# A change to a kernel

A Trainium2 kernel in raw Bass. Each change is traced through the code before it is run; then its result is given, and at the end why.

## The inputs

From the reference program:

~~~python
kernel_name = 'mk_sandwich_d1_jaxref_r8_f3b1ac'
~~~

The reference program's inputs, by name, type and shape:

~~~text
L0_attn_hidden_states: float32 [2, 512, 512]
L0_attn_in_proj_w: float32 [10304, 512]
L0_attn_conv_weight: float32 [6144, 4]
L0_attn_conv_bias: float32 [6144]
L0_attn_dt_bias: float32 [64]
L0_attn_A_log: float32 [64]
L0_attn_D: float32 [64]
L0_attn_norm_weight: float32 [4096]
L0_attn_out_proj_w: float32 [512, 4096]
L0_ffn_gate_q: int32 [1792, 512]
L0_ffn_gate_s: float32 [1792, 4]
L0_ffn_up_q: int32 [1792, 512]
L0_ffn_up_s: float32 [1792, 4]
L0_ffn_down_q: int32 [512, 1792]
L0_ffn_down_s: float32 [512, 14]
~~~

## The kernel

This version passes the check below. Parts that the changes do not touch are left out, as marked.

~~~python
from contextlib import ExitStack
import concourse.bass as bass
from concourse import mybir
F32 = mybir.dt.float32
F32R = mybir.dt.float32r
I32 = mybir.dt.int32
ALU = mybir.AluOpType
ACT = mybir.ActivationFunctionType
P = 128
DM = 512
NB, L = 2, 512
T = NB * L
NH, HD, NS = 64, 64, 128
NG = 8
HG = NH // NG
Q = 128
NC = L // Q
NT = T // Q
KT = DM // P
GW = HG * HD
CT = GW // P
NTILE = 2 + 2 * CT
NCONV = 2 + CT
TAPS = 4
NPAR = NCONV * (TAPS + 1) + 2 * CT
PD, PNW = NCONV * (TAPS + 1), NCONV * (TAPS + 1) + CT
FI = 1792
FT = FI // P
EPS = 1e-5
NU = NB * NG
DT, WE, CUM, DEC = range(4)
TILES = [(True, 0), (True, 1), (True, 2), (False, 0), (True, 3), (True, 4), (True, 5), (False, 1), (False, 2), (False, 3)]
BANKS = [0, 1, 2, 0, 1, 2, 0, 1, 2, 1]
ACC_SLOTS = [k % 2 if conv else None for conv, k in TILES]
ALL_CONV = 7
SLOTS = [([0], [1]), ([2, 3], [4]), ([5], [6, 7]), ([8], [9])]
SPLIT_AT = [1, 1, 2, 2, 3, 3, 4, 4, 5, 5]
AFTER = 2 * NC - 1
def tiles_in_part(p, rounds):
    return [r - p for r in rounds if 0 <= r - p < NT]
def tiles_up_to(n, conv):
    return sum(k == conv for k, _ in TILES[:n])
def last_user(n, same):
    back = [m for m in range(n) if same[m] == same[n]]
    return (back[-1], 0) if back else (max(m for m in range(NTILE) if same[m] == same[n]), 1)
def mixer_and_ffn(nc, x, win, wdt, wo, parg, hpar, consts, gu_q, gu_s, dn_q, dn_s, out):
    cum_dram = nc.dram_tensor("cum_dram", [NH, T], F32, kind="Internal").ap()
    ecum_dram = nc.dram_tensor("ecum_dram", [NH, T], F32, kind="Internal").ap()
    cum_rows = cum_dram.rearrange("(g h) (t i) -> g t h i", g=NG, t=NT)
    ecum_rows = ecum_dram.rearrange("(g k s) (t i) -> g t s k i", g=NG, k=CT, t=NT)
    with ExitStack() as ctx:
        def sem(name):
            return ctx.enter_context(nc.semaphore(name))
        def sb(name, shape, dt, scope=ctx):
            return scope.enter_context(nc.sbuf_tensor(name, shape, dt))
        xT_hi = sb("xT_hi", [P, KT, T], F32R)
        xT_lo = sb("xT_lo", [P, KT, T], F32R)
        oacc = sb("oacc", [P, NT, DM], F32)
# ... lines 59 to 65 left out
        ident, tri, mask4, ones = (con[:, i, :] for i in range(4))
# ... lines 67 to 70 left out
        wo_hi = sb("wo_hi", [P, CT, DM], F32R, mix)
        wo_lo = sb("wo_lo", [P, CT, DM], F32R, mix)
# ... lines 73 to 84 left out
        ysq = sb("ysq", [P, CT * Q], F32, mix)
        zbuf = sb("zbuf", [P, CT, Q], F32, mix)
        z_hi = sb("z_hi", [P, CT, Q], F32R, mix)
        z_lo = sb("z_lo", [P, CT, Q], F32R, mix)
# ... lines 89 to 95 left out
        rms = sb("rms", [P, 2], F32, mix)
# ... lines 97 to 107 left out
        bank = [ctx.enter_context(nc.psum_tensor(f"bank{i}", [P, DM], F32)) for i in range(8)]
        B_OP, B_XT, B_S, B_YD, B_YO = bank[3:8]
# ... lines 110 to 119 left out
        normed, xtp, xt_hi_done, xt_lo_done = (sem(n) for n in ("normed", "xtp", "xt_hi_done", "xt_lo_done"))
        wdt_split, dt_mm, pre_pe, pre_act, pre_dve = (
            sem(n) for n in ("wdt_split", "dt_mm", "pre_pe", "pre_act", "pre_dve"))
        ip_done, tap0, taps, th_done, xc_done = (sem(n) for n in ("ip_done", "tap0", "taps", "th_done", "xc_done"))
# ... lines 124 to 127 left out
        st_done, xt_done, yd_done, yo_done, dh_done, ssq_done, op_done = (
            sem(n) for n in ("st_done", "xt_done", "yd_done", "yo_done", "dh_done", "ssq_done", "op_done"))
        diff_done, e_done, sq_done, z_hi_done = sem("diff_done"), sem("e_done"), sem("sq_done"), sem("z_hi_done")
        sm_done, bt_done, xdt_done, m_done, yl_done, t1_done, y_done, h_done, z_lo_done = (
            sem(n) for n in ("sm_done", "bt_done", "xdt_done", "m_done", "yl_done", "t1_done", "y_done",
                             "h_done", "z_lo_done"))
        ms_done, oacc_done = sem("ms_done"), sem("oacc_done")
        dx_done, xw_done, hd_done, z_done, ysum_half, ysum, r_done = (
            sem(n) for n in ("dx_done", "xw_done", "hd_done", "z_done", "ysum_half", "ysum", "r_done"))
# ... lines 137 to 145 left out
        def wait(eng, s, n):
            if not isinstance(n, int) or n > 0:
                eng.wait_ge(s, n)
        def groups(eng, body):
            body(0)
            with eng.Fori(1, NG - 1) as g:
                body(g)
            body(NG - 1)
        def pairs(eng, body):
            body(0)
            with eng.Fori(1, FT // 2 - 1) as j:
                body(j)
            body(FT // 2 - 1)
        def following(b, c, u, more):
            return (b, c + 1, u) if c < NC - 1 else (1 - b, 0, u + 1) if more else None
        def half(i):
            return slice(i % 2 * DM, (i % 2 + 1) * DM)
        def x2_bank(t):
            return B_XT if t < NC else bank[6 + t % 2]
        def last_group(g):
            return isinstance(g, int) and g == NG - 1
        def steps(g):
            for b in range(NB):
                for c in range(NC):
                    more = not (b == NB - 1 and last_group(g))
                    yield b, c, g * NB + b, (g * NB + b) * NC + c, more, (g + b), 1 - b
        def wait_tile_read(eng, n, u):
            if TILES[n][0]:
                wait(eng, taps, u * NCONV + tiles_up_to(n + 1, True))
            else:
                wait(eng, xc_done, u * NTILE + n + 1)
        def cumb_loads(u, c):
            return u * (NC // 2) + c // 2 + 1
        def ecum_loads(u, c):
            return u + 1 if c == 2 else u * 2 + (c + 1) // 2
        def wait_y(eng, u, q, c):
            if c == 0:
                eng.wait_ge(yl_done, q + 1)
            else:
                eng.wait_ge(y_done, u * (NC - 1) + c)
# ... lines 186 to 197 left out
        def _(sp):
# ... lines 199 to 205 left out
            def load_w(g, n):
                wait(sp, w_hi_done, g * NTILE + n - 1)
                wait(sp, w_lo_done, g * NTILE + n - 1)
                sp.dma_start(w_raw[:, n % 2, :], win[g, :, n, :]).then_inc(s_raw[n % 2], 16)
            def load_wo(g):
                wait(sp, wo_lo_done, g)
                sp.dma_start(wo_raw[:], wo[g]).then_inc(s_woraw, 16)
            def load_cum(g, b, c, u, q):
                t = b * NC + c
                wait(sp, yd_done, q - 1)
                sp.dma_start(cumb[:, c % 2, :, :], cum_rows[g, t].unsqueeze(0).broadcast_to([P, HG, Q])
                             ).then_inc(s_cumb[c % 2], 16)
            def load_ecum(g, b, c, u):
                t = b * NC + c
                if c > 0:
                    wait(sp, y_done, u * (NC - 1) + (0, 0, -1, 1)[c])
                    for par_ in range(2):
                        sp.dma_start(ecum[par_ * HD:(par_ + 1) * HD, c % 2, :, :],
                                     ecum_rows[g, t, par_].unsqueeze(0).broadcast_to([HD, CT, Q])
                                     ).then_inc(s_ecum[c % 2], 16)
# ... lines 226 to 240 left out
            def body(g):
                for b, c, u, q, more, gn, bn in steps(g):
# ... lines 243 to 255 left out
                    elif st == 1:
                        sp.wait_ge(wo_lo_done, NG)
                        for t in range(4):
                            load_x(t)
                    elif st == NC:
                        sp.wait_ge(ip_done, NU * NTILE)
                        load_f(0)
            def load_x(t):
                wait(sp, x2tp, t - 3)
                sp.dma_start(xin[:, t % 4, :], x[t * P:(t + 1) * P, :]).then_inc(s_xin[t % 4], 16)
            def load_f(i):
                wait(sp, f_lo_done, i)
                sp.dma_start(f_q[:], gu_q[i]).then_inc(s_fq, 16)
                sp.dma_start(f_s[:], gu_s[i].unsqueeze(0).broadcast_to([P, 2 * DM])).then_inc(s_fs, 16)
            def load_down(i):
                wait(sp, f_lo_done, FT + max(i - 1, 0))
                w = half(i)
                sp.dma_start(f_q[:, w], dn_q[i]).then_inc(s_down[i % 2], 16)
                sp.dma_start(f_s[:, w], dn_s[i].unsqueeze(0).broadcast_to([P, DM])).then_inc(s_down[i % 2], 16)
            groups(sp, body)
            for t in range(4, NT):
                load_x(t)
            with sp.Fori(1, FT) as i:
                load_f(i)
            for i in range(FT):
                load_down(i)
            for t in range(NT):
                sp.wait_ge(y_out[t % 2], t // 2 + 1)
                sp.dma_start(out[t * P:(t + 1) * P, :], oacc[:, t, :]).then_inc(s_out, 16)
            sp.wait_ge(s_out, 16 * NT)
        @block.tensor
        def _(pe):
            def split_product(o, l_hi, l_lo, r_hi, r_lo, first, final):
                nc.tensor.matmul(o, l_hi, r_hi, start=first, stop=False)
                nc.tensor.matmul(o, l_hi, r_lo, start=False, stop=False)
                return nc.tensor.matmul(o, l_lo, r_hi, start=False, stop=final)
            def project(g, b, n, u):
                k0 = u * NTILE + n
                wait(pe, w_hi_done, g * NTILE + n + 1)
                wait(pe, w_lo_done, g * NTILE + n + 1)
                m, back = last_user(n, BANKS)
                wait_tile_read(pe, m, u - back)
                s = slice(b * L, (b + 1) * L)
                for k in range(KT):
                    last = split_product(bank[BANKS[n]][:], w_hi[:, n, k, :], w_lo[:, n, k, :],
                                         xT_hi[:, k, s], xT_lo[:, k, s], k == 0, k == KT - 1)
                last.then_inc(ip_done, 1)
            def transpose_x(t):
                pe.wait_ge(normed, t + 1)
                wait(pe, xt_lo_done, t - 3)
                for k in range(KT):
                    last = nc.tensor.transpose(bank[4 + t % 4][:, k * P:(k + 1) * P], oacc[:, t, k * P:(k + 1) * P], ident)
                last.then_inc(xtp, 1)
            def dt_product(b):
                pe.wait_ge(xt_lo_done, (b + 1) * NC)
                s = slice(b * L, (b + 1) * L)
                for k in range(KT):
                    last = split_product(bank[3 + b][:], z_hi[:, k, :], z_lo[:, k, :], xT_hi[:, k, s], xT_lo[:, k, s],
                                         k == 0, k == KT - 1)
                last.then_inc(dt_mm, 1)
# ... lines 316 to 326 left out
            def by_tokens(src, o):
                for t in range(NT):
                    last = nc.tensor.transpose(o[:, t * NH:(t + 1) * NH], src[:, t * P:(t + 1) * P], ident[0:NH, 0:NH])
                last.then_inc(pre_pe, 1)
            pe.wait_ge(pre_dve, 6)
            by_tokens(a_h, bank[6])
            pe.wait_ge(pre_dve, 7)
            nc.tensor.matmul(bank[7][:], tri, a_tok, start=True, stop=True).then_inc(pre_pe, 1)
            nc.tensor.matmul(bank[4][:], ones, a_tok, start=True, stop=True).then_inc(pre_pe, 1)
            project(0, 0, 3, 0)
            pe.wait_ge(pre_dve, 8)
# ... lines 338 to 341 left out
            by_tokens(dt_h, bank[3])
            for n in range(4, NTILE - 1):
                project(0, 0, n, 0)
            def sum_squares(q):
                pe.wait_ge(ysum, q + 1)
                wait(pe, oacc_done, q)
                nc.tensor.matmul(B_OP[:, 0:1], ysq[:, 0:Q], ones[:, 0:1], start=True, stop=True).then_inc(ssq_done, 1)
            def out_project(g, q, changes):
                pe.wait_ge(z_hi_done, q + 1)
                pe.wait_ge(z_lo_done, q + 1)
                pe.wait_ge(wo_hi_done, g + 1)
                pe.wait_ge(wo_lo_done, g + 1)
                pe.wait_ge(h_done, changes)
                for k in range(CT):
                    last = split_product(B_OP[:], z_hi[:, k, :], z_lo[:, k, :], wo_hi[:, k, :], wo_lo[:, k, :],
                                         k == 0, k == CT - 1)
                last.then_inc(op_done, 1)
            def by_token(b, c, u, q):
                s = slice(c * Q, (c + 1) * Q)
                pe.wait_ge(xc_done, u * NTILE + ALL_CONV)
                wait(pe, sm_done, q)
                wait(pe, bt_done, q)
                nc.tensor.matmul(B_S[:, 0:Q], xc[:, b, 0, s], xc[:, b, 1, s], start=True, stop=True)
                nc.tensor.transpose(B_S[:, Q:2 * Q], xc[:, b, 0, s], ident).then_inc(st_done, 1)
                wait(pe, xdt_done, q)
                if more_x2 := tiles_in_part(3, [c + NC - 3] if isinstance(u, int) and u == NU - 1 else []):
                    pe.wait_ge(xt_lo_done, NT + more_x2[0] + 1)
                for k in range(CT):
                    last = nc.tensor.transpose(B_XT[:, k * P:(k + 1) * P], xc[:, b, 2 + k, s], ident)
                last.then_inc(xt_done, 1)
            by_token(0, 0, 0, 0)
            project(0, 0, NTILE - 1, 0)
            def body(g):
                for b, c, u, q, more, gn, bn in steps(g):
                    first = isinstance(q, int) and q == 0
                    if not first:
                        sum_squares(q - 1)
                    pe.wait_ge(m_done, q + 1)
                    pe.wait_ge(xdt_done, q + 1)
                    wait(pe, yl_done, q)
                    for h in range(HG):
# ... lines 383 to 386 left out
                    if c > 0:
                        pe.wait_ge(h_done, nd)
                        wait(pe, t1_done, nd - 1)
                        for k in range(CT):
# ... lines 391 to 394 left out
                    if c < NC - 1:
                        pe.wait_ge(xw_done, nd + 1)
                        pe.wait_ge(bt_done, q + 1)
                        wait(pe, ms_done, q)
                        nc.tensor.matmul(B_OP[:], btok[:], xw[:].rearrange("p h d -> p (h d)"),
                                         start=True, stop=True).then_inc(dh_done, 1)
                    if nxt := following(b, c, u, more):
                        by_token(*nxt, q + 1)
                    for n in SLOTS[c][0] if more else []:
                        project(gn, bn, n, u + 1)
                    if last_group(g):
                        for t in tiles_in_part(3, [b * NC + c - 1]):
                            transpose_x2(t, min(q + 2, NU * NC))
                    if not first:
                        if c == NC - 1:
                            pe.wait_ge(ms_done, q)
                        out_project(g if b or c else g - 1, q - 1, u * (NC - 1) + min(c + 1, NC - 1))
                    for n in SLOTS[c][1] if more else []:
                        project(gn, bn, n, u + 1)
            def transpose_x2(t, steps_used):
                pe.wait_ge(x2n_done, t + 1)
                if t < NC:
                    pe.wait_ge(xdt_done, steps_used)
                else:
                    pe.wait_ge(xt_lo_done, NT + t - 1)
                for k in range(KT):
                    last = nc.tensor.transpose(x2_bank(t)[:, k * P:(k + 1) * P], xin[:, t % 4, k * P:(k + 1) * P],
                                               ident)
                last.then_inc(x2tp, 1)
            groups(pe, body)
            sum_squares(NU * NC - 1)
            pe.wait_ge(ms_done, NU * NC)
            out_project(NG - 1, NU * NC - 1, NU * (NC - 1))
            pe.wait_ge(xt_lo_done, NT + NC)
            def pair(j):
                for r in range(2):
                    i = j * 2 + r
                    pe.wait_ge(f_hi_done, i + 1)
                    pe.wait_ge(f_lo_done, i + 1)
                    for b in range(NB):
                        if isinstance(i, int) and i == 0 and b == 1:
                            for t in range(NC, NT):
                                transpose_x2(t, NU * NC)
                            pe.wait_ge(xt_lo_done, 2 * NT)
                        wait(pe, hbuf_done, (i - 2) * NB + b + 1)
                        s = slice(b * L, (b + 1) * L)
                        for m, s_mm in ((0, g_mm), (1, u_mm)):
                            for k in range(KT):
                                w = slice(m * DM + k * P, m * DM + (k + 1) * P)
                                last = split_product(bank[4 * r + 2 * b + m][:], f_hi[:, r, w], f_lo[:, r, w],
                                                     xT_hi[:, k, s], xT_lo[:, k, s], k == 0, k == KT - 1)
                            last.then_inc(s_mm, 1)
            pairs(pe, pair)
            def down(i, t):
                tok = slice(t * P, (t + 1) * P)
                return split_product(bank[t][:], h_hi[:, i, tok], h_lo[:, i, tok], f_hi[:, i % 2, 0:DM],
                                     f_lo[:, i % 2, 0:DM], i == 0, i == FT - 1)
            def wait_down(i):
                pe.wait_ge(h_hi_done, (i + 1) * NB)
                pe.wait_ge(h_lo_done, (i + 1) * NB)
                pe.wait_ge(f_hi_done, FT + i + 1)
                pe.wait_ge(f_lo_done, FT + i + 1)
# ... lines 457 to 469 left out
        def _(act):
            act.wait_ge(s_wdt, 16)
            nc.scalar.activation(z_hi[:], wdt_raw, ACT.Copy).then_inc(wdt_split, 1)
            def split_w(g, n):
                if isinstance(g, int) and g == 0:
                    act.wait_ge(s_raw[n] if n < 2 else s_first[n - 2], 16)
                    src = first_raw[n]
                else:
                    act.wait_ge(s_raw[n % 2], ((g - 1) * (NTILE // 2) + n // 2 + 2) * 16)
                    src = w_raw[:, n % 2, :]
                wait(act, ip_done, ((g - 1) * NB + 1) * NTILE + n + 1)
                nc.scalar.activation(w_hi[:, n, :, :].rearrange("p k c -> p (k c)"), src, ACT.Copy).then_inc(w_hi_done, 1)
# ... lines 482 to 503 left out
            def second_pass(n, u):
                if TILES[n][0]:
                    act.wait_ge(taps, u * NCONV + tiles_up_to(n + 1, True))
                    wait(act, xc_done, u * NTILE + n)
                    nc.scalar.activation(th[:], acc[:, TILES[n][1] % 2, :], ACT.Tanh, scale=0.5).then_inc(th_done, 1)
# ... lines 509 to 517 left out
            def slot(tiles, b, u):
                for n in tiles:
                    if n > 0:
                        second_pass(n - 1, u)
                    first_pass(n, b, u)
# ... lines 523 to 532 left out
            def scale_wo(g):
                act.wait_ge(cpar_done, g * NB + 1)
                act.wait_ge(s_woraw, (g + 1) * 16)
                for k in range(CT):
                    nc.scalar.activation(wo_raw[:, k, :], wo_raw[:, k, :], ACT.Copy,
                                         scale=cpar[:, 0, PNW + k:PNW + k + 1]).then_inc(wo_scaled, 1)
            def decays(b, c, u, q):
                act.wait_ge(s_cumb[c % 2], cumb_loads(u, c) * 16)
                act.wait_ge(cur_done, u + 1)
                for h in range(HG):
                    last = nc.scalar.activation(cumb[:, c % 2, h, :], cumb[:, c % 2, h, :], ACT.Relu, scale=-1.0,
                                                bias=cur[:, b, CUM, c, h:h + 1])
                last.then_inc(diff_done, 1)
                act.wait_ge(diff_done, q + 1)
                nc.scalar.activation(cumb[:, c % 2, :, :], cumb[:, c % 2, :, :], ACT.Exp, scale=-1.0).then_inc(e_done, 1)
# ... lines 548 to 552 left out
            def body(g):
                for b, c, u, q, more, gn, bn in steps(g):
# ... lines 555 to 573 left out
                    if b == 0 and c == 0:
                        wait(act, op_done, q)
                        act.wait_ge(wo_scaled, (g + 1) * CT)
                        nc.scalar.activation(wo_hi[:], wo_raw[:], ACT.Copy).then_inc(wo_hi_done, 1)
                    if not more and c == 1:
                        split_f(0, 0)
            def copy_x2(t):
                act.wait_ge(x2tp, t + 1)
                nc.scalar.activation(xT_hi[:, :, t * P:(t + 1) * P], x2_bank(t)[:].rearrange("p (k i) -> p k i", k=KT),
                                     ACT.Copy).then_inc(xt_hi_done, 1)
            def split_f(i, slot_):
                act.wait_ge(f_w, i + 1)
                wait(act, u_mm, (i - 1) * NB)
                nc.scalar.activation(f_hi[:, slot_, :], f_s[:], ACT.Copy).then_inc(f_hi_done, 1)
            def split_down(i):
                act.wait_ge(f_w, FT + i + 1)
                if i > 1:
                    act.wait_ge(dn_mm, i - 1)
                else:
                    act.wait_ge(u_mm, (FT + i - 1) * NB)
                nc.scalar.activation(f_hi[:, i % 2, 0:DM], f_s[:, half(i)], ACT.Copy).then_inc(f_hi_done, 1)
            groups(act, body)
            for t in range(NC, NT):
                copy_x2(t)
            def pair(j):
                for r in range(2):
                    i = j * 2 + r
                    if isinstance(i, int) and i == FT - 1:
                        split_down(0)
                    else:
                        split_f(i + 1, 1 - r)
                    for b in range(NB):
                        act.wait_ge(g_mm, i * NB + b + 1)
                        wait(act, g_silu, (i - 1) * NB + b + 1)
                        nc.scalar.activation(f_th[:, b, :], bank[4 * r + 2 * b][:], ACT.Tanh, scale=0.5).then_inc(g_th, 1)
                    for b in range(NB):
                        act.wait_ge(hbuf_done, i * NB + b + 1)
                        nc.scalar.activation(h_hi[:, i, b * L:(b + 1) * L], f_th[:, 2 + b, :], ACT.Copy
                                             ).then_inc(h_hi_done, 1)
# ... lines 613 to 621 left out
        def _(pool):
            nc.gpsimd.memset(mhalf[:], -0.5).then_inc(const_set, 1)
            pool.wait_ge(const_set, 1)
            def power(k):
                pool.wait_ge(var_eps, k + 1)
                nc.gpsimd.tensor_tensor(ln_rs[:, k:k + 1], ln_ve[:, k:k + 1], mhalf[:], ALU.pow).then_inc(rstd, 1)
            def split_w(g, n):
                pool.wait_ge(w_hi_done, g * NTILE + n + 1)
                src = first_raw[n] if isinstance(g, int) and g == 0 else w_raw[:, n % 2, :]
                nc.gpsimd.tensor_tensor(w_lo[:, n, :, :].rearrange("p k c -> p (k c)"), src,
                                        w_hi[:, n, :, :].rearrange("p k c -> p (k c)").bitcast(F32), ALU.subtract
                                        ).then_inc(w_lo_done, 1)
# ... lines 634 to 640 left out
            def over(table, b, c):
                return cur[:, b, table, c, :].unsqueeze(2).broadcast_to([P, HG, HD])
            def skip_term(b, c, u, q):
                pool.wait_ge(xc_done, u * NTILE + ALL_CONV)
                pool.wait_ge(cpar_done, u + 1)
                wait(pool, sq_done, q)
                wait(pool, z_done, q)
                nc.gpsimd.tensor_tensor(ybuf[:], xc[:, b, 2:2 + CT, c * Q:(c + 1) * Q],
                                        cpar[:, b, PD:PD + CT].unsqueeze(2).broadcast_to([P, CT, Q]), ALU.mult
                                        ).then_inc(dx_done, 1)
            def state_terms(b, c, u, q):
                nd = u * (NC - 1) + c
                pool.wait_ge(cur_done, u + 1)
                if c < NC - 1:
                    pool.wait_ge(xdt_done, q + 1)
                    wait(pool, dh_done, nd)
                    nc.gpsimd.tensor_tensor(xw[:], xdt[:], over(WE, b, c), ALU.mult).then_inc(xw_done, 1)
                    if c > 0:
                        pool.wait_ge(h_done, nd)
                        nc.gpsimd.tensor_tensor(hdec[:], hst[:], over(DEC, b, c), ALU.mult).then_inc(hd_done, 1)
            def root(q):
                pool.wait_ge(ms_done, q + 1)
                wait(pool, oacc_done, q)
                nc.gpsimd.tensor_tensor(rms[:, 1:2], rms[:, 0:1], mhalf[:], ALU.pow).then_inc(r_done, 1)
            state_terms(0, 0, 0, 0)
            pool.wait_ge(w_lo_done, NTILE)
            skip_term(0, 0, 0, 0)
            def body(g):
                for b, c, u, q, more, gn, bn in steps(g):
                    if not (isinstance(q, int) and q == 0):
                        root(q - 1)
                    wait_y(pool, u, q, c)
                    pool.wait_ge(xc_done, (u + 1) * NTILE)
                    wait(pool, z_hi_done, q)
                    wait(pool, z_lo_done, q)
                    nc.gpsimd.tensor_tensor(zbuf[:], ybuf[:], gate[:, b, :, c * Q:(c + 1) * Q], ALU.mult
                                            ).then_inc(z_done, 1)
                    nxt = following(b, c, u, more)
                    if nxt:
                        state_terms(*nxt, q + 1)
                    pool.wait_ge(sq_done, q + 1)
                    nc.gpsimd.tensor_tensor(ysq[:, 0:2 * Q], ysq[:, 0:2 * Q], ysq[:, 2 * Q:4 * Q], ALU.add
                                            ).then_inc(ysum_half, 1)
                    pool.wait_ge(ysum_half, q + 1)
                    nc.gpsimd.tensor_tensor(ysq[:, 0:Q], ysq[:, 0:Q], ysq[:, Q:2 * Q], ALU.add).then_inc(ysum, 1)
                    if nxt:
                        skip_term(*nxt, q + 1)
                    pool.wait_ge(z_hi_done, q + 1)
                    wait(pool, op_done, q)
                    nc.gpsimd.tensor_tensor(z_lo[:], zbuf[:], z_hi[:].bitcast(F32), ALU.subtract).then_inc(z_lo_done, 1)
                    if b == 0 and c == 0:
                        pool.wait_ge(wo_hi_done, g + 1)
                        nc.gpsimd.tensor_tensor(wo_lo[:], wo_raw[:], wo_hi[:].bitcast(F32), ALU.subtract
                                                ).then_inc(wo_lo_done, 1)
# ... lines 695 to 702 left out
            def powers_x2(r):
                for p in (1, 0):
                    for t in tiles_in_part(p, [r]):
                        power(NT + 2 * t + p)
            def split_f(k, slot_, src):
                w = src.stop - src.start
                pool.wait_ge(f_hi_done, k + 1)
                nc.gpsimd.tensor_tensor(f_lo[:, slot_, 0:w], f_s[:, src], f_hi[:, slot_, 0:w].bitcast(F32), ALU.subtract
                                        ).then_inc(f_lo_done, 1)
            def add_residual(t):
                pool.wait_ge(fin_n, t + 1)
                nc.gpsimd.tensor_tensor(oacc[:, t, :], oacc[:, t, :], f_th[:, 0, :], ALU.add).then_inc(y_out[0], 1)
            groups(pool, body)
            root(NU * NC - 1)
            for r in range(AFTER, NT + 1):
                powers_x2(r)
            with pool.Fori(0, FT // 2 - 1) as j:
                for r in range(2):
                    split_f(j * 2 + r + 1, 1 - r, slice(0, 2 * DM))
            split_f(FT - 1, 1, slice(0, 2 * DM))
            for i in range(FT):
                split_f(FT + i, i % 2, half(i))
            for t in range(NT):
# ... lines 726 to 729 left out
        def _(dve):
            def moments(k, src):
                nc.vector.bn_stats(ln_st[:, k, :], src).then_inc(stats, 1)
                dve.wait_ge(stats, k + 1)
                nc.vector.bn_aggr(ln_mv[:, k, :], ln_st[:, k, :]).then_inc(aggr, 1)
                dve.wait_ge(aggr, k + 1)
                nc.vector.tensor_scalar(ln_ve[:, k:k + 1], ln_mv[:, k, 1:2], EPS, None, ALU.add).then_inc(var_eps, 1)
            def normalize(k, dst, src):
                dve.wait_ge(rstd, k + 1)
                return nc.vector.tensor_scalar(dst, src, ln_mv[:, k, 0:1], ln_rs[:, k:k + 1], ALU.subtract, ALU.mult)
# ... lines 740 to 784 left out
            def second_use(n, b, u):
                conv, k = TILES[n]
                if conv:
                    dve.wait_ge(th_done, u * NTILE + n + 1)
                    wait(dve, dx_done, (u - 1) * NC)
                    wait(dve, yd_done, (u - 1) * NC)
                    wait(dve, yo_done, (u - 1) * (NC - 1))
                    nc.vector.scalar_tensor_tensor(out=xc[:, b, k, :], in0=th[:], scalar=1.0, in1=acc[:, k % 2, :],
                                                   op0=ALU.add, op1=ALU.mult).then_inc(xc_done, 1)
            def slot(tiles, b, u, before_last=None):
                for n in tiles:
                    if n > 0:
                        second_use(n - 1, b, u)
                    if before_last and n == tiles[-1]:
                        before_last()
                    first_use(n, b, u)
# ... lines 801 to 830 left out
            def by_unit(table, b):
                return tab[:, b::NB, table, :, :].rearrange("p g c h -> p c g h")
            def by_token(flat, b):
                return flat[:, b * (DM // 2):(b + 1) * (DM // 2)].rearrange("p (c g h) -> p c g h", c=NC, h=HG)
# ... lines 835 to 858 left out
            dve.wait_ge(pre_act, 7)
            nc.vector.tensor_scalar(ecum_h, ecum_h, 0.5, None, ALU.mult).then_inc(pre_dve, 1)
            slot([4], 0, 0)
            dve.wait_ge(pre_dve, 15)
            copy_params(0, 0, 0)
            nc.vector.memset(oacc[:, NT - 1, :], 0.0).then_inc(pre_step, 1)
            slot(range(5, ALL_CONV + 1), 0, 0)
            dve.wait_ge(pre_step, 4)
            def mean_square(q):
                dve.wait_ge(ssq_done, q + 1)
                wait(dve, r_done, q)
                nc.vector.tensor_scalar(rms[:, 0:1], B_OP[:, 0:1], 1.0 / GW, EPS, ALU.mult, ALU.add
                                        ).then_inc(ms_done, 1)
            def gather_out(g, t, q):
                dve.wait_ge(op_done, q + 1)
                dve.wait_ge(r_done, q + 1)
                if isinstance(g, int) and g == 0:
                    nc.vector.tensor_scalar(oacc[:, t, :], B_OP[:], rms[:, 1:2], None, ALU.mult).then_inc(oacc_done, 1)
                else:
                    nc.vector.scalar_tensor_tensor(out=oacc[:, t, :], in0=B_OP[:], scalar=rms[:, 1:2], in1=oacc[:, t, :],
                                                   op0=ALU.mult, op1=ALU.add).then_inc(oacc_done, 1)
            def matrix(b, c, u, q):
                nd = u * (NC - 1) + c
                dve.wait_ge(st_done, q + 1)
                wait(dve, dh_done, nd)
                nc.vector.tensor_tensor(smask[:], B_S[:, 0:Q], mask4, ALU.mult).then_inc(sm_done, 1)
                nc.vector.tensor_copy(btok[:], B_S[:, Q:2 * Q]).then_inc(bt_done, 1)
                dve.wait_ge(xt_done, q + 1)
                wait(dve, yd_done, q)
                wait(dve, xw_done, nd)
                dve.wait_ge(cur_done, u + 1)
                nc.vector.tensor_tensor(xdt[:], B_XT[:].rearrange("p (h d) -> p h d", h=HG),
                                        cur[:, b, DT, c, :].unsqueeze(2).broadcast_to([P, HG, HD]), ALU.mult
                                        ).then_inc(xdt_done, 1)
                dve.wait_ge(e_done, q + 1)
                dve.wait_ge(sm_done, q + 1)
                nc.vector.tensor_tensor(cumb[:, c % 2, :, :], cumb[:, c % 2, :, :], smask[:].unsqueeze(1).broadcast_to([P, HG, Q]), ALU.mult
                                        ).then_inc(m_done, 1)
            matrix(0, 0, 0, 0)
            slot(range(ALL_CONV + 1, NTILE), 0, 0)
            def body(g):
                for b, c, u, q, more, gn, bn in steps(g):
# ... lines 901 to 906 left out
                    if c > 0:
                        dve.wait_ge(yo_done, nd)
                        dve.wait_ge(s_ecum[c % 2], ecum_loads(u, c) * 32)
                        nc.vector.tensor_tensor(ecum[:, c % 2, :, :], B_YO[:].rearrange("p (k i) -> p k i", k=CT),
                                                ecum[:, c % 2, :, :], ALU.mult).then_inc(t1_done, 1)
                        dve.wait_ge(yl_done, q + 1)
                        dve.wait_ge(t1_done, nd)
                        nc.vector.tensor_tensor(ybuf[:], ybuf[:], ecum[:, c % 2, :, :], ALU.add).then_inc(y_done, 1)
                    if c < NC - 1:
                        dve.wait_ge(dh_done, nd + 1)
                        hflat = hst[:].rearrange("p h d -> p (h d)")
                        if c == 0:
                            wait(dve, yo_done, u * (NC - 1))
                            nc.vector.tensor_copy(hflat, B_OP[:]).then_inc(h_done, 1)
                        else:
                            dve.wait_ge(hd_done, u * (NC - 2) + c)
                            nc.vector.tensor_tensor(hflat, B_OP[:], hdec[:].rearrange("p h d -> p (h d)"), ALU.add
                                                    ).then_inc(h_done, 1)
                    if nxt := following(b, c, u, more):
                        matrix(*nxt, q + 1)
# ... lines 927 to 929 left out
                        dve.wait_ge(s_scr, 32)
                    slot(SLOTS[c][0] if more else [], bn, u + 1)
                    if last_group(g):
                        for p in (3, 2, 1):
                            for t in tiles_in_part(p, [b * NC + c - 1]):
                                x2_part(p, t)
                    if not first:
                        gather_out(g if b or c else g - 1, (b * NC + c - 1) % NT, q - 1)
                    if last_group(g):
                        for t in tiles_in_part(0, [b * NC + c - 1]):
                            x2_part(0, t)
                    if more:
                        slot(SLOTS[c][1], bn, u + 1, lambda: mean_square(q))
                    else:
                        mean_square(q)
                        if c == 1:
                            dequant(0)
            def x2_part(p, t):
                k = NT + 2 * t
                if p == 0:
                    dve.wait_ge(oacc_done, NU * NC - NT + t + 1)
                    moments(k, oacc[:, t, :])
                elif p == 1:
                    normalize(k, oacc[:, t, :], oacc[:, t, :]).then_inc(ln1, 1)
                    dve.wait_ge(ln1, t + 1)
                    dve.wait_ge(s_xin[t % 4], (t // 4 + 1) * 16)
                    nc.vector.tensor_tensor(oacc[:, t, :], oacc[:, t, :], xin[:, t % 4, :], ALU.add).then_inc(x2_done, 1)
                    dve.wait_ge(x2_done, t + 1)
                    moments(k + 1, oacc[:, t, :])
                elif p == 2:
                    normalize(k + 1, xin[:, t % 4, :], oacc[:, t, :]).then_inc(x2n_done, 1)
                else:
                    dve.wait_ge(xt_hi_done, NT + t + 1)
                    sl = slice(t * P, (t + 1) * P)
                    nc.vector.tensor_tensor(xT_lo[:, :, sl], x2_bank(t)[:].rearrange("p (k i) -> p k i", k=KT),
                                            xT_hi[:, :, sl].bitcast(F32), ALU.subtract).then_inc(xt_lo_done, 1)
            def dequant(i):
                dve.wait_ge(s_fq, (i + 1) * 16)
                dve.wait_ge(s_fs, (i + 1) * 16)
                nc.vector.tensor_tensor(f_s[:], f_q[:], f_s[:], ALU.mult).then_inc(f_w, 1)
            def dequant_down(i):
                dve.wait_ge(s_down[i % 2], (i // 2 + 1) * 32)
                nc.vector.scalar_tensor_tensor(out=f_s[:, half(i)], in0=f_q[:, half(i)], scalar=0.5, in1=f_s[:, half(i)],
                                               op0=ALU.mult, op1=ALU.mult).then_inc(f_w, 1)
            groups(dve, body)
            gather_out(NG - 1, NT - 1, NU * NC - 1)
            for r in range(AFTER, NT + 3):
                for p in (3, 2, 1, 0):
                    for t in tiles_in_part(p, [r]):
                        x2_part(p, t)
            def pair(j):
                for r in range(2):
                    i = j * 2 + r
                    if isinstance(i, int) and i == FT - 1:
                        dequant_down(0)
                    else:
                        dequant(i + 1)
                    for b in range(NB):
                        n = i * NB + b
                        hb = f_th[:, 2 + b, :]
                        dve.wait_ge(g_th, n + 1)
                        wait(dve, h_hi_done, (i - 1) * NB + b + 1)
                        wait(dve, h_lo_done, (i - 1) * NB + b + 1)
                        nc.vector.scalar_tensor_tensor(out=hb, in0=f_th[:, b, :], scalar=1.0,
                                                       in1=bank[4 * r + 2 * b][:], op0=ALU.add, op1=ALU.mult
                                                       ).then_inc(g_silu, 1)
                        dve.wait_ge(u_mm, n + 1)
                        dve.wait_ge(g_silu, n + 1)
                        nc.vector.tensor_tensor(hb, bank[4 * r + 2 * b + 1][:], hb, ALU.mult).then_inc(hbuf_done, 1)
                        dve.wait_ge(h_hi_done, n + 1)
                        hs = (slice(None), i, slice(b * L, (b + 1) * L))
                        nc.vector.tensor_tensor(h_lo[hs], hb, h_hi[hs].bitcast(F32), ALU.subtract).then_inc(h_lo_done, 1)
# ... lines 1002 to 1004 left out
            def shift(t):
                k = 3 * NT + t
                dve.wait_ge(rstd, k + 1)
                nc.vector.scalar_tensor_tensor(out=ln_sh[:, t:t + 1], in0=ln_mv[:, k, 0:1], scalar=-1.0, in1=ln_rs[:, k:k + 1],
                                               op0=ALU.mult, op1=ALU.mult).then_inc(shift_done, 1)
            def add_residual(t):
                dve.wait_ge(fin_n, t + 1)
                nc.vector.tensor_tensor(oacc[:, t, :], oacc[:, t, :], f_th[:, 1, :], ALU.add).then_inc(y_out[1], 1)
# ... lines 1013 to 1027 left out
    def tiles(rows, n):
        return rows.reshape(NG, n, P, KT, P).transpose(0, 4, 1, 3, 2)
# ... lines 1030 to 1038 left out
    def by_partition(v, n):
        return v.reshape(NG, n, P, -1).transpose(2, 0, 1, 3).reshape(P, NG, -1)
# ... lines 1041 to 1062 left out
def kernel(**inputs):
# ... lines 1064 to 1068 left out
    for name, v in lay_out({k: np.asarray(v) for k, v in inputs.items()}).items():
        v = np.ascontiguousarray(v)
        arrays[f"in_{name}"] = v
        args[name] = nc.dram_tensor(f"in_{name}", v.shape, mybir.dt.from_np(v.dtype), kind="ExternalInput").ap()
    out = nc.dram_tensor("out_0", (T, DM), F32, kind="ExternalOutput").ap()
# ... lines 1074 to 1077 left out
~~~

## The check

Each version is built for the chip and then run in the instruction-level simulator with its race detector on. The run must end, and the outputs must be finite and agree with the reference within bounds. A version can fail by a data race, a semaphore race, a deadlock, NaN or inf, wrong values, a read of memory that it has not written, or a refusal by the build. The simulator fills memory that was never written with NaN and refuses most reads of bytes that still belong to an earlier tile. The race detector takes semaphore waits and drains, with what follows from them, as order. Queue order serves between TensorE's matmuls and transposes, except in the row-tile case below; on another engine it does not order a compute instruction's write after an earlier compute instruction's read, whatever the distance. It also counts as data races, when nothing orders them, two engines on one PSUM bank and 32-partition quadrant, reads included; two matmuls from different row tiles of one tiling mode into one bank and quadrant; and two Pool instructions in which different Q7 cores both read or both write the same 16 partitions, the cores being counted from each operand's start partition. A wait on an engine's compute instruction covers its earlier compute instructions. Most reads of SBUF or PSUM bytes last written under another tensor's name are refused, padding included.

## Change 1, to the kernel above

~~~diff
--- before.py
+++ after.py
@@ -160,6 +160,10 @@
             return (b, c + 1, u) if c < NC - 1 else (1 - b, 0, u + 1) if more else None
         def half(i):
             return slice(i % 2 * DM, (i % 2 + 1) * DM)
+        def in_last_unit(q):
+            return isinstance(q, int) and q >= (NU - 1) * NC
+        def ssq_bank(q):
+            return bank[0] if in_last_unit(q) else B_OP
         def x2_bank(t):
             return B_XT if t < NC else bank[6 + t % 2]
         def last_group(g):
@@ -274,8 +278,10 @@
                 sp.dma_start(f_s[:, w], dn_s[i].unsqueeze(0).broadcast_to([P, DM])).then_inc(s_down[i % 2], 16)
             groups(sp, body)
             for t in range(4, NT):
+                if t == 6:
+                    load_f(1)
                 load_x(t)
-            with sp.Fori(1, FT) as i:
+            with sp.Fori(2, FT) as i:
                 load_f(i)
             for i in range(FT):
                 load_down(i)
@@ -342,10 +348,12 @@
             by_tokens(dt_h, bank[3])
             for n in range(4, NTILE - 1):
                 project(0, 0, n, 0)
-            def sum_squares(q):
+            def sum_squares(q, changes):
                 pe.wait_ge(ysum, q + 1)
-                wait(pe, oacc_done, q)
-                nc.tensor.matmul(B_OP[:, 0:1], ysq[:, 0:Q], ones[:, 0:1], start=True, stop=True).then_inc(ssq_done, 1)
+                if not in_last_unit(q):
+                    wait(pe, oacc_done, q)
+                    pe.wait_ge(h_done, changes)
+                nc.tensor.matmul(ssq_bank(q)[:, 0:1], ysq[:, 0:Q], ones[:, 0:1], start=True, stop=True).then_inc(ssq_done, 1)
             def out_project(g, q, changes):
                 pe.wait_ge(z_hi_done, q + 1)
                 pe.wait_ge(z_lo_done, q + 1)
@@ -375,7 +383,7 @@
                 for b, c, u, q, more, gn, bn in steps(g):
                     first = isinstance(q, int) and q == 0
                     if not first:
-                        sum_squares(q - 1)
+                        sum_squares(q - 1, u * (NC - 1) + c)
                     pe.wait_ge(m_done, q + 1)
                     pe.wait_ge(xdt_done, q + 1)
                     wait(pe, yl_done, q)
@@ -395,7 +403,10 @@
                     if c < NC - 1:
                         pe.wait_ge(xw_done, nd + 1)
                         pe.wait_ge(bt_done, q + 1)
-                        wait(pe, ms_done, q)
+                        if in_last_unit(q) and c > 0:
+                            pe.wait_ge(oacc_done, q - 1)
+                        else:
+                            wait(pe, ms_done, q)
                         nc.tensor.matmul(B_OP[:], btok[:], xw[:].rearrange("p h d -> p (h d)"),
                                          start=True, stop=True).then_inc(dh_done, 1)
                     if nxt := following(b, c, u, more):
@@ -406,7 +417,7 @@
                         for t in tiles_in_part(3, [b * NC + c - 1]):
                             transpose_x2(t, min(q + 2, NU * NC))
                     if not first:
-                        if c == NC - 1:
+                        if c == NC - 1 and more:
                             pe.wait_ge(ms_done, q)
                         out_project(g if b or c else g - 1, q - 1, u * (NC - 1) + min(c + 1, NC - 1))
                     for n in SLOTS[c][1] if more else []:
@@ -422,10 +433,13 @@
                                                ident)
                 last.then_inc(x2tp, 1)
             groups(pe, body)
-            sum_squares(NU * NC - 1)
+            sum_squares(NU * NC - 1, NU * (NC - 1))
+            transpose_x2(NC, NU * NC)
+            pe.wait_ge(oacc_done, NU * NC - 1)
+            out_project(NG - 1, NU * NC - 1, NU * (NC - 1))
+            transpose_x2(NC + 1, NU * NC)
+            pe.wait_ge(xt_lo_done, NT + NC)
             pe.wait_ge(ms_done, NU * NC)
-            out_project(NG - 1, NU * NC - 1, NU * (NC - 1))
-            pe.wait_ge(xt_lo_done, NT + NC)
             def pair(j):
                 for r in range(2):
                     i = j * 2 + r
@@ -433,7 +447,7 @@
                     pe.wait_ge(f_lo_done, i + 1)
                     for b in range(NB):
                         if isinstance(i, int) and i == 0 and b == 1:
-                            for t in range(NC, NT):
+                            for t in range(NC + 2, NT):
                                 transpose_x2(t, NU * NC)
                             pe.wait_ge(xt_lo_done, 2 * NT)
                         wait(pe, hbuf_done, (i - 2) * NB + b + 1)
@@ -593,6 +607,7 @@
                     act.wait_ge(u_mm, (FT + i - 1) * NB)
                 nc.scalar.activation(f_hi[:, i % 2, 0:DM], f_s[:, half(i)], ACT.Copy).then_inc(f_hi_done, 1)
             groups(act, body)
+            split_f(1, 1)
             for t in range(NC, NT):
                 copy_x2(t)
             def pair(j):
@@ -600,7 +615,7 @@
                     i = j * 2 + r
                     if isinstance(i, int) and i == FT - 1:
                         split_down(0)
-                    else:
+                    elif not (isinstance(i, int) and i == 0):
                         split_f(i + 1, 1 - r)
                     for b in range(NB):
                         act.wait_ge(g_mm, i * NB + b + 1)
@@ -676,14 +691,13 @@
                     nc.gpsimd.tensor_tensor(zbuf[:], ybuf[:], gate[:, b, :, c * Q:(c + 1) * Q], ALU.mult
                                             ).then_inc(z_done, 1)
                     nxt = following(b, c, u, more)
-                    if nxt:
-                        state_terms(*nxt, q + 1)
                     pool.wait_ge(sq_done, q + 1)
                     nc.gpsimd.tensor_tensor(ysq[:, 0:2 * Q], ysq[:, 0:2 * Q], ysq[:, 2 * Q:4 * Q], ALU.add
                                             ).then_inc(ysum_half, 1)
                     pool.wait_ge(ysum_half, q + 1)
                     nc.gpsimd.tensor_tensor(ysq[:, 0:Q], ysq[:, 0:Q], ysq[:, Q:2 * Q], ALU.add).then_inc(ysum, 1)
                     if nxt:
+                        state_terms(*nxt, q + 1)
                         skip_term(*nxt, q + 1)
                     pool.wait_ge(z_hi_done, q + 1)
                     wait(pool, op_done, q)
@@ -714,12 +728,12 @@
                 nc.gpsimd.tensor_tensor(oacc[:, t, :], oacc[:, t, :], f_th[:, 0, :], ALU.add).then_inc(y_out[0], 1)
             groups(pool, body)
             root(NU * NC - 1)
+            split_f(1, 1, slice(0, 2 * DM))
             for r in range(AFTER, NT + 1):
                 powers_x2(r)
-            with pool.Fori(0, FT // 2 - 1) as j:
+            with pool.Fori(1, FT // 2) as j:
                 for r in range(2):
-                    split_f(j * 2 + r + 1, 1 - r, slice(0, 2 * DM))
-            split_f(FT - 1, 1, slice(0, 2 * DM))
+                    split_f(j * 2 + r, r, slice(0, 2 * DM))
             for i in range(FT):
                 split_f(FT + i, i % 2, half(i))
             for t in range(NT):
@@ -867,7 +881,7 @@
             def mean_square(q):
                 dve.wait_ge(ssq_done, q + 1)
                 wait(dve, r_done, q)
-                nc.vector.tensor_scalar(rms[:, 0:1], B_OP[:, 0:1], 1.0 / GW, EPS, ALU.mult, ALU.add
+                nc.vector.tensor_scalar(rms[:, 0:1], ssq_bank(q)[:, 0:1], 1.0 / GW, EPS, ALU.mult, ALU.add
                                         ).then_inc(ms_done, 1)
             def gather_out(g, t, q):
                 dve.wait_ge(op_done, q + 1)
@@ -930,20 +944,22 @@
                         dve.wait_ge(s_scr, 32)
                     slot(SLOTS[c][0] if more else [], bn, u + 1)
                     if last_group(g):
-                        for p in (3, 2, 1):
+                        for p in (3, 2):
                             for t in tiles_in_part(p, [b * NC + c - 1]):
                                 x2_part(p, t)
                     if not first:
                         gather_out(g if b or c else g - 1, (b * NC + c - 1) % NT, q - 1)
                     if last_group(g):
+                        for t in tiles_in_part(1, [b * NC + c - 1]):
+                            x2_part(1, t)
+                        if not more:
+                            mean_square(q)
                         for t in tiles_in_part(0, [b * NC + c - 1]):
                             x2_part(0, t)
                     if more:
                         slot(SLOTS[c][1], bn, u + 1, lambda: mean_square(q))
-                    else:
-                        mean_square(q)
-                        if c == 1:
-                            dequant(0)
+                    elif c == 1:
+                        dequant(0)
             def x2_part(p, t):
                 k = NT + 2 * t
                 if p == 0:
@@ -972,17 +988,24 @@
                 nc.vector.scalar_tensor_tensor(out=f_s[:, half(i)], in0=f_q[:, half(i)], scalar=0.5, in1=f_s[:, half(i)],
                                                op0=ALU.mult, op1=ALU.mult).then_inc(f_w, 1)
             groups(dve, body)
+            dequant(1)
+            x2_part(2, NT - 3)
+            x2_part(1, NT - 2)
             gather_out(NG - 1, NT - 1, NU * NC - 1)
-            for r in range(AFTER, NT + 3):
-                for p in (3, 2, 1, 0):
-                    for t in tiles_in_part(p, [r]):
-                        x2_part(p, t)
+            x2_part(0, NT - 1)
+            x2_part(3, NT - 4)
+            x2_part(2, NT - 2)
+            x2_part(1, NT - 1)
+            x2_part(3, NT - 3)
+            x2_part(2, NT - 1)
+            x2_part(3, NT - 2)
+            x2_part(3, NT - 1)
             def pair(j):
                 for r in range(2):
                     i = j * 2 + r
                     if isinstance(i, int) and i == FT - 1:
                         dequant_down(0)
-                    else:
+                    elif not (isinstance(i, int) and i == 0):
                         dequant(i + 1)
                     for b in range(NB):
                         n = i * NB + b
~~~

### Trace

1. The hunks, in order.
 - Helpers `in_last_unit` (an integer q ≥ 60) and `ssq_bank` (bank 0, else B_OP = bank 3).
 - SP: `load_f(1)` goes before `load_x(6)`; its Fori starts at 2.
 - `sum_squares`: in the last unit it uses bank 0 and waits on neither `oacc_done` nor `h_done`; elsewhere it gains an `h_done` wait.
 - State matmul into B_OP: in the last unit with c > 0 it waits `oacc_done` ≥ q-1 in place of `ms_done` ≥ q.
 - `out_project` at c == 3: the `ms_done` wait now applies only where `more` holds.
 - PE tail: transposes 4 and 5 surround the last `out_project`, which waits `oacc_done` ≥ 63.
 - ACT, Pool and DVE: weight block 1 is split before the pair loop.
 - Pool: `state_terms` moves after `ysum`.
 - DVE: `mean_square` reads `ssq_bank(q)`; x2 part 1 moves after `gather_out`; the tail is unrolled.

2. Constants: NC = 4, NT = 8, NU = 16, NTILE = 10, FT = 14. The last unit is u = 15, b = 1, q = 60..63, all in `body(NG - 1)` with an integer g. Inside the Fori q is no integer, so B_OP is chosen on both PE and DVE. Both sides pass the same q to `ssq_bank`, so writer and reader agree.

3. Is bank 0 free at `sum_squares(60)`, issued at PE step 61? Its projection users are n = 0, 3, 6; the last is n = 6 of unit 15, a conv tile. `by_token` of unit 15 already waited `xc_done` ≥ 15*10+7, which comes after the taps on that tile. Unit 15 has `more` False, so nothing projects again. Can `sum_squares(61)` overwrite column 0 while `mean_square(60)` reads it? PE waits `ysum` ≥ 62; Pool issued that after `root(60)`, which waited `ms_done` ≥ 61. Ordered. The FFN's first write to bank 0 follows `pe.wait_ge(ms_done, NU * NC)`.

4. Does moving `state_terms` behind `ysum` lose an order? `ysum` used to imply Pool's `h_done` wait, which protected DVE's read of the state product in B_OP. The new `pe.wait_ge(h_done, changes)` replaces it: at q = 1, changes = 1, exactly the first state copy. In the last unit the sum goes to bank 0, so that order is not needed.

5. State matmul in the last unit. At q = 61 it waits `oacc_done` ≥ 60, i.e. `gather_out` of 59, the previous reader of B_OP. At q = 62 it waits 61, the gather of 60. At q = 60 it keeps `ms_done` ≥ 60, which covers the sum of 59 still placed in B_OP. At q = 63 (c = 3) there is no state matmul, hence no such wait.

6. So what orders `out_project(62)`, issued at PE step 63, after DVE's `gather_out(61)`? Both touch B_OP, all 128 partitions. The gather sits at DVE step 62: `gather_out(g if b or c else g - 1, ..., q - 1)`, reading `in0=B_OP[:]` and incrementing `oacc_done` to 62. Before the change PE waited `ms_done` ≥ 63, from `mean_square(62)`, later on DVE than that gather. With `if c == NC - 1 and more:` that wait is gone, as `more` is False.

7. The remaining printed waits of PE up to that write, apart from `wo_hi_done` and `wo_lo_done` ≥ 8, which PE already waited for at earlier steps:
 - `ysum` ≥ 63: Pool step 62. Its earlier waits include `root(61)` with `ms_done` ≥ 62 and `oacc_done` ≥ 61 (gather of 60), y at DVE step 62, and `sq_done`.
 - `m_done` and `xdt_done` ≥ 64: `matrix(63)`, called at DVE step 62 before the gather.
 - `yl_done` ≥ 63, `t1_done` ≥ 47, `h_done` ≥ 48: DVE step 62, and t1 and h are printed ahead of the gather.
 - `transpose_x2(3)` waits `x2n_done` ≥ 4: part 2 of tile 3 has r = 5, so q = 62, in the `(3, 2)` loop that stands before the gather.
 - `z_lo_done` ≥ 63: Pool step 62, after `op_done` ≥ 62, which is PE's own `out_project(61)`.
 - `z_hi_done` ≥ 63: ACT step 62; its lines are left out, and the printed ACT waits never name `oacc_done` or a DVE increment after the gather.
 Each of these can be met while `gather_out(61)` has not read B_OP. Part 0 of tile 5 follows the gather, and Pool's power for it is in unseen lines, but PE's printed waits at step 63 do not reach `rstd`.

8. Does PE need such an order in the first place? `out_project(61)` fills B_OP, the gather reads it, and `out_project(62)` starts a new accumulation on the same bank and quadrants. PE and DVE are different engines, so queue order gives nothing. The Trainium skill's PSUM page says the hardware does not arbitrate a TensorE write against a VectorE read of one bank and quadrant, and that a semaphore must guard the bank. Here that is an unordered write after read. The last projection, of 63, does carry `oacc_done` ≥ 63 and is closed.

9. Deadlock in the tail? DVE step 63: part 3 of tile 3 follows PE's transpose 3; gather(62); part 1 of tile 5; `mean_square(63)` needs `sum_squares(63)`, which PE reaches without it; part 0 of tile 6. PE's transpose 4 needs `x2n_done` ≥ 5, made at DVE step 63. `dequant(1)` needs `load_f(1)`, which follows `load_x(5)` (`x2tp` ≥ 2) and `f_lo_done` ≥ 1. The moment indices run 19, 20, 21, 22, 23, so `var_eps` counts agree with Pool's powers. No cycle is seen.

10. Weight blocks: block 1 uses slot 1 everywhere, the Pool Fori runs i = 2..13 with slot r, and ACT and DVE skip i = 0's prefetch. Counts of `f_w`, `f_hi_done` and `f_lo_done` stay in step.

11. Weighing: bank 0, the moved `state_terms` and the unrolled tail close. What stays open is B_OP at q = 63, between `gather_out(61)` and `out_project(62)`, where the dropped `ms_done` wait was the only printed order. The unseen ACT lines are the sole doubt. The forecast is a data race on bank 3.

Verdict before the run: it fails with a data race (chance of passing: 14 in 100).

### Result

The version failed with a data race.

~~~text
PsumBankConflict: PSUM bank conflict (core 0): PE WRITE(bank3) and the earlier DVE READ(bank3) both use PSUM bank 3, partitions 0-31, and nothing orders them: the earlier instruction is DVE instruction #1171 and engine PE is only synchronized with DVE instructions through #1170.
Prior Instruction I-7397 : DVE TensorScalarPtr wait:S[r_done]>=62 out=[dt.float32@oacc_set+2560:[[4096, 128], [1, 512]]] in=[dt.float32@bank3_set:[[512, 128], [1, 512]], dt.float32@rms_set+1:[[2, 128], [1, 1]], dt.float32@oacc_set+2560:[[4096, 128], [1, 512]]] op0=AluOpType.mult reverse0=False op1=AluOpType.add reverse1=False apply_transpose=False is_tensor_scalar_addr=False is_scalar_tensor_tensor=True is_tensor_tensor_scan=False negate_second_output=False  update:S[oacc_done]++1
Current Instruction I-2841 :  PE Matmult wait:S[h_done]>=48 out=[dt.float32@bank3_set:[[512, 128], [1, 512]]] in=[dt.float32r@wo_hi_set:[[2048, 128], [1, 512]], dt.float32r@z_hi_set:[[512, 128], [1, 128]]] start_tensor_calc=True stop_tensor_calc=False tile_size=(128, 128) tile_position=(0, 0) 
~~~

## Trying a fix

Steps 6 to 8 found it. DVE instruction #1171, waiting `r_done` ≥ 62, is `gather_out(61)`. PE, synchronized through #1170, starts `out_project(62)` on bank 3 with `h_done` ≥ 48. A repair must make PE wait `oacc_done` ≥ 62 where `more` is False.

~~~diff
--- before.py
+++ after.py
@@ -418,6 +418,9 @@
                             transpose_x2(t, min(q + 2, NU * NC))
                     if not first:
-                        if c == NC - 1 and more:
-                            pe.wait_ge(ms_done, q)
+                        if c == NC - 1:
+                            if more:
+                                pe.wait_ge(ms_done, q)
+                            else:
+                                pe.wait_ge(oacc_done, q - 1)
                         out_project(g if b or c else g - 1, q - 1, u * (NC - 1) + min(c + 1, NC - 1))
                     for n in SLOTS[c][1] if more else []:
~~~

At q = 63 the new wait counts the gather of 61 before `out_project(62)`. That gather needs `out_project(61)` and `root(61)`, both issued before PE needs it, so no cycle arises. At q = 61 and 62 the state matmul already waits for the gathers of 59 and 60, and the tail waits for 62. A second fault may hide in the reordered tail or left-out ACT lines, but the printed bank 0 and `x2_part` orders close. Chance of passing: 88 in 100.

The patched version passed the check.

The run confirms that the patched version ends in the simulator without the conflict and without a deadlock; it was not run on a chip. The patch cures the fault: it keeps the narrowed `ms_done` wait and gives up only the overlap of `out_project(62)` with `gather_out(61)`. "A repair must make PE wait `oacc_done` ≥ 62" is too strong: restoring `ms_done` ≥ 63 there would also order them. No run tested the other hunks alone.

## Why change 1 failed

The rule is the check's: two engines on one PSUM bank and quadrant need an order between them. The PSUM page of the Trainium skill says a chip does not arbitrate: an overlap raises `PSUM_COLLISION` and reads can return wrong data.

Before the change two printed waits gave that order, `oacc_done` ≥ 62 in `sum_squares(62)` and the later `ms_done` ≥ 63. The change drops both at the last step.

The trace in hindsight. Steps 6 to 8 decided it: they leave no wait between `gather_out(61)` and `out_project(62)`. Two statements do not hold. In step 11 the dropped `ms_done` wait was not "the only printed order", since `sum_squares(62)` had also waited `oacc_done` ≥ 62. "The unseen ACT lines are the sole doubt" is false as well: step 7 also rested on the left-out increment of `yl_done`, PE's definition of `nd` and part of Pool's powers. The first run settles these for bank 3. Step 7's closing words about `rstd` are too broad: `x2n_done` ≥ 4 does reach `rstd` through tile 3's `normalize`, but only an earlier power than the one for tile 5. The first run stopped at the conflict and so left the deadlock and count checks of steps 9 and 10 open. The patched version's pass agrees with both, and no second fault showed.

To carry over. When a wait is limited to fewer steps, list every buffer or PSUM bank that its semaphore also ordered through the producer's earlier instructions, and find, for each step that loses the wait and still needs the order, which other wait gives it.
